# A change to a kernel

A Trainium2 kernel in raw Bass. Each change is traced through the code before it is run; then its result is given, and at the end why.

## The inputs

From the reference program:

~~~python
kernel_name = 'mk_macaron_d1_jaxref_r8_f735e7'
_drawn_inputs = setup_inputs
def setup_inputs(seed: int=0):
    np.random.seed(seed)
    _w = jnp.asarray
    def _L0_attn_setup():
        import jax, jax.numpy as jnp
        import numpy as np
        D_MODEL = 128
        N_HEADS = 16
        D_HEAD = D_MODEL // N_HEADS
        EPS = 1e-06
        B, N = (1, 256)
        def _phi(x):
            return jax.nn.elu(x) + 1.0
        def _split_heads(y, b, n):
            return y.reshape(b, n, N_HEADS, D_HEAD).transpose(0, 2, 1, 3)
        key = jax.random.key(seed)
        ks = jax.random.split(key, 10)
        s = 1.0 / np.sqrt(D_MODEL)
        return {'x': jax.random.normal(ks[0], (B, N, D_MODEL), dtype=jnp.float32), 'mask': jnp.tril(jnp.ones((N, N), dtype=bool)), 'Wq': jax.random.normal(ks[1], (D_MODEL, D_MODEL), dtype=jnp.float32) * s, 'bq': jax.random.normal(ks[2], (D_MODEL,), dtype=jnp.float32) * s, 'Wk': jax.random.normal(ks[3], (D_MODEL, D_MODEL), dtype=jnp.float32) * s, 'bk': jax.random.normal(ks[4], (D_MODEL,), dtype=jnp.float32) * s, 'Wv': jax.random.normal(ks[5], (D_MODEL, D_MODEL), dtype=jnp.float32) * s, 'bv': jax.random.normal(ks[6], (D_MODEL,), dtype=jnp.float32) * s, 'Wo': jax.random.normal(ks[7], (D_MODEL, D_MODEL), dtype=jnp.float32) * s, 'bo': jax.random.normal(ks[8], (D_MODEL,), dtype=jnp.float32) * s}
    _L0_attn_in = _L0_attn_setup()
    def _L0_ffn_setup():
        import jax, jax.numpy as jnp
        import numpy as np
        NUM_EXPERTS = 8
        TOP_K = 2
        B, S, D, DF = (4, 256, 128, 512)
        key = jax.random.key(seed)
        ks = jax.random.split(key, 5)
        scale_in = 1.0 / np.sqrt(D)
        scale_ff = 1.0 / np.sqrt(DF)
        return {'x': jax.random.normal(ks[0], (B, S, D), dtype=jnp.float32), 'Wg': jax.random.normal(ks[1], (D, NUM_EXPERTS), dtype=jnp.float32) * scale_in, 'W1': jax.random.normal(ks[2], (NUM_EXPERTS, D, DF), dtype=jnp.float32) * scale_in, 'b1': jnp.zeros((NUM_EXPERTS, DF), dtype=jnp.float32), 'W2': jax.random.normal(ks[3], (NUM_EXPERTS, DF, D), dtype=jnp.float32) * scale_ff, 'b2': jnp.zeros((NUM_EXPERTS, D), dtype=jnp.float32)}
    _L0_ffn_in = _L0_ffn_setup()
    _d = {'L0_attn_x': _L0_attn_in['x'], 'L0_attn_mask': _L0_attn_in['mask'], 'L0_attn_Wq': _L0_attn_in['Wq'], 'L0_attn_bq': _L0_attn_in['bq'], 'L0_attn_Wk': _L0_attn_in['Wk'], 'L0_attn_bk': _L0_attn_in['bk'], 'L0_attn_Wv': _L0_attn_in['Wv'], 'L0_attn_bv': _L0_attn_in['bv'], 'L0_attn_Wo': _L0_attn_in['Wo'], 'L0_attn_bo': _L0_attn_in['bo'], 'L0_ffn_Wg': _L0_ffn_in['Wg'], 'L0_ffn_W1': _L0_ffn_in['W1'], 'L0_ffn_b1': _L0_ffn_in['b1'], 'L0_ffn_W2': _L0_ffn_in['W2'], 'L0_ffn_b2': _L0_ffn_in['b2']}
    _x0 = _d['L0_attn_x']
    _d['L0_attn_x'] = jax.random.normal(jax.random.fold_in(jax.random.key(seed), 1), (1, 2048, 128), dtype=_x0.dtype)
    del _x0
    return _d
def setup_inputs(seed=0):
    import zlib
    import numpy as np
    out = dict(_drawn_inputs(seed))
    spreads = {'L0_ffn_b1': (0.0, 0.1), 'L0_ffn_b2': (0.0, 0.1)}
    factors = {'L0_attn_bq': 22.089, 'L0_attn_bk': 26.072, 'L0_attn_Wq': 3.116}
    for name, (base, spread) in spreads.items():
        noise = np.random.default_rng([zlib.crc32(name.encode()), seed]).standard_normal(out[name].shape)
        drawn = base * np.exp(spread * noise) if base else spread * noise
        out[name] = jnp.asarray(drawn.astype(out[name].dtype))
    for name, factor in factors.items():
        out[name] = (out[name] * factor).astype(out[name].dtype)
    return out
~~~

## The kernel

This version passes the check below. Parts that the changes do not touch are left out, as marked.

~~~python
from contextlib import ExitStack
import concourse.bass as bass
from concourse import mybir
F32 = mybir.dt.float32
F32R = mybir.dt.float32r
BF16 = mybir.dt.bfloat16
F16 = mybir.dt.float16
I32 = mybir.dt.int32
U32 = mybir.dt.uint32
ALU = mybir.AluOpType
ACT = mybir.ActivationFunctionType
AX = mybir.AxisListType
P = 128
RING = 3
def at_least(eng, sem, value):
    if isinstance(value, int) and value <= 0:
        return
    eng.wait_ge(sem, value)
def macaron_kernel(nc, x_d, xT_d, Wa, ba, Wg, W1b, W2, b2, out_d):
    D, T = xT_d.shape
    E, DF = W2.shape[0], W2.shape[1]
    H, DH = 16, D // 16
    NT = T // P
    FC = DF // P
    TOPK = 2
    NL = TOPK * T // P
    NS = NL + E - 1
    QD = 3 * D
    VE = DH + 1
    LN_EPS, ATT_EPS = 1e-5, 1e-6
    CH = 4
    WARM_GATE = (4, 5)
    ACT_NORMS = 11
    ACT_STORE = 2
    WARM_COUNTS, WARM_HOTS, WARM_INVERSE, WARM_EXPERTS, WARM_PREFIX = 8, 4, 4, 4, 8
    NC = NT // CH
    KT = TOPK * NT
    HOT_GROUPS = ((("v", 16, 24), ("v", 0, 8), ("v", 8, 16), ("v", 24, 29), ("v", 29, 32)),
                  (("a", 21, 26), ("v", 0, 8), ("v", 8, 15), ("a", 26, 32), ("v", 15, 19), ("v", 19, 21)))
    HOTS = [[(a, b) for who, a, b in g if who == "v"] for g in HOT_GROUPS]
    ACT_HOTS = [[(a, b) for who, a, b in g if who == "a"] for g in HOT_GROUPS]
    WEIGHTS = 6
    PLACES = 2
    TURNS = 2
    BEHIND = 1
    AHEAD = 4
    ACTS = 3
    ITEM_STEPS = 22
    LAG = 22
    LANDED = 4
    EARLY = T // P // 4 - 1
    assert D == P and NS % RING == 0 and WEIGHTS % RING == 0 and WEIGHTS % ACTS == 0 and T & (T - 1) == 0
    with ExitStack() as ctx:
        def sb(name, shape, dt=F32):
            return ctx.enter_context(nc.sbuf_tensor(name, shape, dt))
        def sem(name):
            return ctx.enter_context(nc.semaphore(name))
        banks = ctx.enter_context(nc.psum_tensor("banks", [P, 8, 512], F32))
        ident = sb("ident", [P, P])
        blank = sb("blank", [P, 4 * P], BF16)
        tri = sb("tri", [P, P])
        strict_bf = sb("strict_bf", [P, P], BF16)
        ones_bf = sb("ones_bf", [P, P], BF16)
        per_feature = sb("per_feature", [1, P])
        center = sb("center", [P, P])
        before = sb("before", [P, E, E])
        upto = sb("upto", [P, E, E])
        head_mask = sb("head_mask", [P, VE, H])
        slot_no = sb("slot_no", [P, NS])
        lane_no = sb("lane_no", [P, P], F16)
        token_no = sb("token_no", [P, NT, NL], F16)
        own_lane = sb("own_lane", [P, TOPK])
        w2 = sb("w2", [P, E * DF])
        w1b = sb("w1b", [P, WEIGHTS, DF + FC])
        b2_blk = sb("b2_blk", [P, CH * P])
        wg = sb("wg", [P, E])
        wg_mid = sb("wg_mid", [P, E + 1])
        w_attn = sb("w_attn", [P, QD + P + E])
        turned_w = sb("turned_w", [P, 2, P])
        gate_bo = sb("gate_bo", [P, E])
        x_gate = sb("x_gate", [P, NT, E])
        std_2 = sb("std_2", [P, NT])
        gate = sb("gate", [P, NT, E])
        bias = sb("bias", [1, QD + P])
        w_fold = sb("w_fold", [P, QD + E + P])
        x = sb("x", [P, NT, P])
        rows_sb = sb("rows_sb", [P, 2 * NT * P])
        xn = rows_sb[:, 0:NT * P].rearrange("p (t d) -> p t d", d=P)
        xnT = rows_sb[:, NT * P:]
        xgT = rows_sb
        neg_mean = sb("neg_mean", [P, NT])
        spread = sb("spread", [P, NT])
        stats = sb("stats", [P, NT, 6])
        m_sum = sb("m_sum", [P, NT])
        m_dif = sb("m_dif", [P, NT])
        v_sum = sb("v_sum", [P, NT])
        v_dif = sb("v_dif", [P, NT])
        mean = sb("mean", [P, NT])
        var = sb("var", [P, NT])
        std = sb("std", [P, NT])
        minus_half = sb("minus_half", [P, NT])
        rstd = sb("rstd", [P, NT])
        shift = sb("shift", [P, NT])
        halves_3 = sb("halves_3", [P, CH, 2])
        apart_3 = sb("apart_3", [P, CH])
        apart_quarter_3 = sb("apart_quarter_3", [P, CH])
        var_3 = sb("var_3", [P, CH])
        halves_scale = sb("halves_scale", [P, CH, 2])
        quarter = sb("quarter", [P, CH])
        eps = sb("eps", [P, CH])
        rstd_3 = sb("rstd_3", [P, NT])
        shift_3 = sb("shift_3", [P, NT])
        logit = sb("logit", [P, NT, E])
        beats = sb("beats", [P, NT, E, E - 1])
        rank = sb("rank", [P, NT, E])
        is_rank = sb("is_rank", [P, TOPK, NT, E])
        chosen = sb("chosen", [P, NT, E], BF16)
        below = sb("below", [P, E, E])
        start = sb("start", [P, E])
# ... lines 120 to 179 left out
        qT = sb("qT", [P, 2, P])
        kv = sb("kv", [P, 2, DH, P])
        state = sb("state", [P, H * VE])
        state_raw = sb("state_raw", [P, H * VE])
        terms = sb("terms", [P, VE, H, DH + 1])
        att_eps = sb("att_eps", [P, 1])
        local = sb("local", [P, VE, H])
        rden = sb("rden", [P, H])
        merged = sb("merged", [P, 2, P])
        mT = sb("mT", [P, 2, P])
        xn_rows = [nc.dram_tensor(f"xn_rows{f}", [T, D], F32).ap() for f in range(2)]
        y_rows = [nc.dram_tensor(f"y_rows{f}", [TOPK * T, D], F32).ap() for f in range(2)]
        x_in = [sem(f"x_in{c}") for c in range(NC)]
        wg_in, w2_in, b2_in, attn_in = map(sem, ("wg_in", "w2_in", "b2_in", "attn_in"))
        w1b_in = [sem(f"w1b_in{r}") for r in range(WEIGHTS)]
        experts_ready, expert_w_ready = sem("experts_ready"), sem("expert_w_ready")
        w_all_ready, w_allT_ps, w_allT_sb = map(
            sem, ("w_all_ready", "w_allT_ps", "w_allT_sb"))
        half_ready, diag_ready, mix_ps, x_mid = map(sem, ("half_ready", "diag_ready", "mix_ps", "x_mid"))
        const_step, consts, blank_ready = sem("const_step"), sem("consts"), sem("blank_ready")
        center_ready, fold_ps, fold_sb, bo_added = map(sem, ("center_ready", "fold_ps", "fold_sb", "bo_added"))
        shift_step = sem("shift_step")
        dve_step = sem("dve_step")
        spread_ready, std_ready, shift_ready = sem("spread_ready"), sem("std_ready"), sem("shift_ready")
        xT_in = [sem(f"xT_in{c}") for c in range(NC)]
        mean_ready, rstd_ready, mid_sb = sem("mean_ready"), sem("rstd_ready"), sem("mid_sb")
        xn_pool = sem("xn_pool")
        xn_ready, xn_stored = sem("xn_ready"), sem("xn_stored")
        xnT_ps, xnT_sb, logits_ps = sem("xnT_ps"), sem("xnT_sb"), sem("logits_ps")
        chosen_ready, counts_ps, before_ps = sem("chosen_ready"), sem("counts_ps"), sem("before_ps")
        stats_ready = sem("stats_ready")
        att_var, att_rstd, ln3_root, ln3_step, ln3_ready = map(
            sem, ("att_var", "att_rstd", "ln3_root", "ln3_step", "ln3_ready"))
        hi_ready, ranks_ready, gap_step = map(sem, ("hi_ready", "ranks_ready", "gap_step"))
        inter_ps = sem("inter_ps")
        turned_ps, turned_sb, gate_w_ps, gate_w_sb = map(sem, ("turned_ps", "turned_sb", "gate_w_ps", "gate_w_sb"))
        gate_sb = sem("gate_sb")
        val_ready, hot_ready, back_ps = sem("val_ready"), sem("hot_ready"), sem("back_ps")
        table_ready, pair_ready = sem("table_ready"), sem("pair_ready")
        lo_ready, off_ready, act_hot_ready = sem("lo_ready"), sem("off_ready"), sem("act_hot_ready")
        gap_ready, gap_exp_ready = sem("gap_ready"), sem("gap_exp_ready")
        gathered = [sem(f"gathered{n}") for n in range(NL)]
        scattered = [sem(f"scattered{r}") for r in range(LANDED)]
        last_ready, landed_ready = sem("last_ready"), sem("landed_ready")
        xg_ps, xg_sb, h_ps, h_gelu = map(sem, ("xg_ps", "xg_sb", "h_ps", "h_gelu"))
        y_ps, y_sb = map(sem, ("y_ps", "y_sb"))
        y_loaded = [sem(f"y_loaded{c}") for c in range(NC)]
        xa_sb, xa_ps, xaT_sb, qkv_ps = map(sem, ("xa_sb", "xa_ps", "xaT_sb", "qkv_ps"))
        neg_sb, exp_sb, v_sb, phi_sb = map(sem, ("neg_sb", "exp_sb", "v_sb", "phi_sb"))
        qT_ps, qT_sb, kv_sb, prefix_ps = map(sem, ("qT_ps", "qT_sb", "kv_sb", "prefix_ps"))
        state_ps, state_sb, raw_sb = map(sem, ("state_ps", "state_sb", "raw_sb"))
        prod_sb, local_sb, inter_sb, rden_sb = map(sem, ("prod_sb", "local_sb", "inter_sb", "rden_sb"))
        merged_sb, m_ps, mT_sb, proj_ps, x_attn = map(sem, ("merged_sb", "m_ps", "mT_sb", "proj_ps", "x_attn"))
        x_final, out_stored = sem("x_final"), sem("out_stored")
        item_step, tiles_ready, zeroed = sem("item_step"), sem("tiles_ready"), sem("zeroed")
        def xg_bank(n): return banks[:, n % TURNS, 0:P]
        def turned(i):
            return min(i + 3 + min(max(i, 0) // 3, AHEAD - 2), NL)
        def y_bank(r): return banks[:, 5 + r, 0:P]
        def h_bank(r): return banks[:, 2 + r, :]
        w_allT_bank = banks[:, 7, 0:P]
        def mix_bank(c): return banks[:, (1, 2, 0, 3)[c], :]
        PARTS = (((0, NT // 2), (NT // 2, NT)), ((0, NT - 2), (NT - 2, NT)))
        def logit_bank(k):
            return banks[:, (6, 0)[k], 0:NT * (E + 1)]
        def parts_done(f, k):
            return len(PARTS[0]) * f + k + 1
        before_bank = banks[:, 7, 0:NT * E]
        count_bank = banks[:, 1, 0:E]
        back_bank = banks[:, 0, 0:2 * NL]
        prefix_bank = banks[:, 0:3, 0:VE // 3 * P]
        qkv_bank = banks[:, 4, 0:QD + E]
        xa_bank, qT_bank = banks[:, 5, 0:P], banks[:, 5, P:2 * P]
        turned_bank, gate_w_bank = banks[:, 2, 0:2 * P], banks[:, 3, 0:2 * E]
        inter_bank = banks[:, 3, 0:H * VE]
        proj_bank, m_bank = banks[:, 6, 0:P + E], banks[:, 6, 2 * P:3 * P]
        state_bank = banks[:, 7, 0:H * VE]
        def uses(r, ring, n):
            return (n - 1 - r) // ring + 1
# ... lines 259 to 288 left out
                def stage(i, r):
                    e = sp.value_load(expert_i[P - 1:P, bass.ds(i, 1)], min_val=0, max_val=E - 1)
                    at_least(sp, h_gelu, base + i - WEIGHTS + 1)
                    sp.dma_start(w1b[:, r, :], W1b[bass.ds(e, 1), :, :].rearrange("a p n -> (a p) n")).then_inc(w1b_in[r], 16)
# ... lines 293 to 314 left out
        def _(pool):
# ... lines 316 to 360 left out
            def logit_gap(f):
                pool.wait_ge(ranks_ready, TOPK * (f + 1))
                both = logit[:, :, :].unsqueeze(1).to_broadcast([P, TOPK, NT, E])
                g.tensor_tensor(won[:, :, :, :], is_rank[:, :, :, :], both, ALU.mult).then_inc(gap_step, 1)
                pool.wait_ge(gap_step, 5 * f + 1)
# ... lines 366 to 387 left out
                def turned_for(f, n):
                    turns = 3 * n // 5 - 2
                    return NL * f + turns if turns > 0 else 0
                def gather(n):
                    g.indirect_dma_start(
                        out=xg[:, n, :], out_offset=None, in_=xn_rows[f][:, :],
                        in_offset=bass.IndirectOffsetOnAxis(ap=src_row[:, n:n + 1], axis=0),
                    ).then_inc(gathered[n], 16)
# ... lines 396 to 410 left out
            def reciprocal_root(k):
                a, b = k * CH, (k + 1) * CH
                pool.wait_ge(att_var, min(k, 1) + 1)
                g.tensor_tensor(rstd[:, a:b], var[:, a:b], minus_half[:, a:b], ALU.pow).then_inc(att_rstd, 1)
            ffn_moves(0)
            reciprocal_root(0)
            def outer(i):
                r = i % 2
                pool.wait_ge(phi_sb, i + 1)
                pool.wait_ge(v_sb, i + 1)
                at_least(pool, prefix_ps, i - 1)
                k4 = qk[:, r, P:2 * P].rearrange("p (h d) -> p h d", h=H).unsqueeze(1).to_broadcast([P, DH, H, DH])
                v4 = vx[:, r, 0:DH, :].unsqueeze(3).to_broadcast([P, DH, H, DH])
                o4 = kv[:, r, :, :].rearrange("p e (h d) -> p e h d", h=H)
                g.tensor_tensor(o4, k4, v4, ALU.mult).then_inc(kv_sb, 1)
# ... lines 426 to 440 left out
            def ln3_roots(b):
                t = b * CH
                pool.wait_ge(ln3_step, b * 7 + 7)
                g.tensor_tensor(rstd_3[:, t:t + CH], var_3[:, :], minus_half[:, 0:CH], ALU.pow).then_inc(ln3_root, 1)
                pool.wait_ge(ln3_root, b + 1)
                g.tensor_tensor(shift_3[:, t:t + CH], halves_3[:, :, 0], rstd_3[:, t:t + CH], ALU.mult).then_inc(ln3_ready, 1)
            def add_bo(j):
                pool.wait_ge(xa_sb, 2 * j + 2)
                x2 = x[:, 2 * j:2 * j + 2, :]
                g.tensor_tensor(x2, x2, w_fold[:, QD + E:].unsqueeze(1).to_broadcast([P, 2, P]), ALU.add).then_inc(bo_added, 1)
            def own_heads(i):
                pool.wait_ge(raw_sb, i + 1)
                pool.wait_ge(inter_ps, i + 1)
                g.tensor_tensor(state[:, :], state_raw[:, :], head_mask[:, :, :].rearrange("p e h -> p (e h)"),
                                ALU.mult).then_inc(state_sb, 1)
# ... lines 456 to 475 left out
        def _(act):
            s = nc.scalar
            def ffn(f):
                if f == 0:
                    act.wait_ge(center_ready, 1)
                    s.activation(warm[:, f, 2:3], eps[:, 0:1], ACT.Sqrt)
                    act.wait_ge(fold_ps, 1)
                    s.copy(wg_mid[:, 0:E], banks[:, 1, 0:E]).then_inc(mid_sb, 1)
                    for t in range(NT):
                        if t % CH == 0:
# ... lines 486 to 510 left out
                if f == 0:
                    act.wait_ge(fold_ps, 2)
                    s.copy(w_fold[:, 0:QD], banks[:, 4, 0:QD]).then_inc(fold_sb, 1)
                    s.copy(w_fold[:, QD:QD + E], wg_mid[:, 0:E]).then_inc(fold_sb, 1)
                    s.copy(w_fold[:, QD + E:], banks[:, 4, QD:]).then_inc(fold_sb, 1)
                s.activation(warm[:, f, 0:1], tri[:, 0:1], ACT.Exp)
                def rows(n):
                    act.wait_ge(xg_ps, NL * f + n + 1)
                    s.copy(xgT[:, n * P:(n + 1) * P], xg_bank(n)).then_inc(xg_sb, 1)
                def gap_weight():
                    act.wait_ge(gap_ready, f + 1)
                    s.activation(gap_exp[:, :], gap[:, :], ACT.Exp).then_inc(gap_exp_ready, 1)
                    s.activation(warm[:, f, 1:2], tri[:, 0:1], ACT.Gelu_apprx_tanh)
                base = NS * f
                gap_weight()
                if f == 0:
                    act.wait_ge(turned_ps, 2)
                    s.copy(turned_w[:, :, :].rearrange("p a n -> p (a n)"), turned_bank).then_inc(turned_sb, 1)
                    act.wait_ge(gate_w_ps, 2)
                    s.copy(w_attn[:, QD + P:], gate_w_bank[:, 0:E]).then_inc(gate_w_sb, 1)
                    s.copy(gate_bo[:, :], gate_w_bank[:, E:2 * E]).then_inc(gate_w_sb, 1)
                rows(0)
                def step(i):
                    for n in range(turned(i - 1), turned(i)):
                        rows(n)
                    act.wait_ge(h_ps, base + i + 1)
                    at_least(act, y_ps, base + i - ACTS + 1)
                    for c in range(FC):
                        ins = s.activation(h_act[:, i % ACTS, c * P:(c + 1) * P], h_bank(i % RING)[:, c * P:(c + 1) * P],
                                           ACT.Gelu_apprx_tanh, bias=w1b[:, i % WEIGHTS, DF + c:DF + c + 1])
                    ins.then_inc(h_gelu, 1)
                def weights(t):
                    s.activation(diag[:, t, :], ident[:, :], ACT.Copy, scale=half_w[:, 0, t:t + 1]).then_inc(diag_ready, 1)
                rows(1)
                step(0)
                act.wait_ge(w_allT_ps, f + 1)
                s.copy(w_allT[:, :], w_allT_bank).then_inc(w_allT_sb, 1)
                step(1)
                step(2)
# ... lines 550 to 554 left out
                    step(i)
                if f == 0:
                    s.activation(warm[:, f, 2:3], tri[:, 0:1], ACT.Exp)
            ffn(0)
            def norm_3(t):
                act.wait_ge(ln3_ready, t // CH + 1)
                s.activation(xn[:, t, :], x[:, t, :], ACT.Identity,
                             bias=shift_3[:, t:t + 1], scale=rstd_3[:, t:t + 1]).then_inc(xn_ready, 1)
            def norm(i):
                if i % CH == 0:
                    act.wait_ge(shift_ready, i // CH + 1)
                at_least(act, xa_ps, i - 1)
                s.activation(xa[:, i % 2, :], x[:, i, :], ACT.Identity,
                             bias=shift[:, i:i + 1], scale=rstd[:, i:i + 1]).then_inc(xa_sb, 1)
            def earlier(i):
                act.wait_ge(inter_ps, i + 1)
                at_least(act, local_sb, i)
                s.copy(terms[:, 0:DH, :, DH], inter_bank[:, 0:DH * H].rearrange("p (e h) -> p e h", h=H)).then_inc(inter_sb, 1)
                s.activation(terms[:, DH, :, DH], inter_bank[:, DH * H:], ACT.Identity, bias=att_eps[:, :]).then_inc(inter_sb, 1)
            def pre(i):
                r = i % 2
                act.wait_ge(xa_ps, i + 1)
                at_least(act, qkv_ps, i - 1)
                s.copy(xaT[:, r, :], xa_bank).then_inc(xaT_sb, 1)
                if i >= 2:
                    earlier(i - 2)
                act.wait_ge(qkv_ps, i + 1)
                at_least(act, exp_sb, i - 1)
                s.activation(neg[:, r, :], qkv_bank[:, 0:2 * P], ACT.Relu, scale=-1.0).then_inc(neg_sb, 1)
                at_least(act, kv_sb, i - 1)
                at_least(act, state_ps, i - 1)
                s.copy(vx[:, r, 0:DH, :], qkv_bank[:, 2 * P:QD].rearrange("p (h d) -> p d h", h=H)).then_inc(v_sb, 1)
                s.activation(x_gate[:, i, :], qkv_bank[:, QD:], ACT.Copy, scale=std_2[:, i:i + 1]).then_inc(gate_sb, 1)
                act.wait_ge(neg_sb, i + 1)
                at_least(act, phi_sb, i - 1)
                s.activation(expo[:, r, :], neg[:, r, :], ACT.Exp, scale=-1.0).then_inc(exp_sb, 1)
            def post(i):
                act.wait_ge(m_ps, i + 1)
                at_least(act, proj_ps, i - 1)
                s.copy(mT[:, i % 2, :], m_bank).then_inc(mT_sb, 1)
            act.wait_ge(consts, 16)
            norm(0)
            norm(1)
            pre(0)
            pre(1)
            norm(2)
            NORM_LAG = 2 * CH + 3
            for i in range(NT):
                act.wait_ge(qT_ps, i + 1)
                at_least(act, inter_ps, i - 1)
                s.copy(qT[:, i % 2, :], qT_bank).then_inc(qT_sb, 1)
                if i:
                    post(i - 1)
                if i + 2 < NT:
                    pre(i + 2)
                else:
                    earlier(i)
                if i + 1 < NT:
                    act.wait_ge(state_ps, i + 1)
                    at_least(act, state_sb, i)
                    s.copy(state_raw[:, :], state_bank).then_inc(raw_sb, 1)
                if i + 3 < NT:
                    norm(i + 3)
                if i >= NORM_LAG:
                    norm_3(i - NORM_LAG)
            post(NT - 1)
            for t in range(NT - NORM_LAG, NT):
                norm_3(t)
            ffn(1)
        @block.vector
        def _(dve):
            v = nc.vector
            steps = [0]
            def link(ins):
                steps[0] += 1
                ins.then_inc(dve_step, 1)
                dve.wait_ge(dve_step, steps[0])
            def variance(a, b, done):
                me, mo = stats[:, a:b, 1], stats[:, a:b, 4]
                v.tensor_tensor(m_sum[:, a:b], me, mo, ALU.add).then_inc(dve_step, 1)
                v.tensor_tensor(v_sum[:, a:b], stats[:, a:b, 2], stats[:, a:b, 5], ALU.add).then_inc(dve_step, 1)
                steps[0] += 2
                link(v.tensor_tensor(m_dif[:, a:b], me, mo, ALU.subtract))
                v.tensor_scalar(mean[:, a:b], m_sum[:, a:b], 0.5, None, ALU.mult).then_inc(dve_step, 1)
                steps[0] += 1
                link(v.scalar_tensor_tensor(out=v_dif[:, a:b], in0=m_dif[:, a:b], scalar=0.25, in1=m_dif[:, a:b],
                                            op0=ALU.mult, op1=ALU.mult))
                link(v.scalar_tensor_tensor(out=v_dif[:, a:b], in0=v_sum[:, a:b], scalar=1.0 / D, in1=v_dif[:, a:b],
                                            op0=ALU.mult, op1=ALU.add))
                v.tensor_scalar(var[:, a:b], v_dif[:, a:b], LN_EPS, None, ALU.add).then_inc(done, 1)
            def attention_shift(k):
                a, b = k * CH, (k + 1) * CH
                dve.wait_ge(att_rstd, k + 1)
                v.tensor_tensor(std_2[:, a:b], var[:, a:b], rstd[:, a:b], ALU.mult).then_inc(shift_step, 1)
                v.scalar_tensor_tensor(out=shift[:, a:b], in0=mean[:, a:b], scalar=-1.0, in1=rstd[:, a:b],
                                       op0=ALU.mult, op1=ALU.mult).then_inc(shift_step, 1)
                dve.wait_ge(shift_step, 2 * k + 2)
                v.tensor_scalar(shift[:, a:b], shift[:, a:b], 1.0, None, ALU.add).then_inc(shift_ready, 1)
            def gate_and_route(f):
                for k, (a, b) in enumerate(PARTS[f]):
                    n = b - a
                    if f == 0:
                        dve.wait_ge(logits_ps, k + 1)
                        raw = logit_bank(k).rearrange("p (t e) -> p t e", t=NT)
                        link(v.tensor_copy(logit[:, a:b, :], raw[:, a:b, 0:E]))
                    else:
                        dve.wait_ge(x_attn, 2 * b)
                        dve.wait_ge(gate_w_sb, 2)
                        link(v.tensor_tensor(logit[:, a:b, :], gate[:, a:b, :], gate_bo[:, :].unsqueeze(1).to_broadcast([P, n, E]), ALU.add))
                    if f == 0:
                        v.tensor_scalar(neg_mean[:, a:b], raw[:, a:b, E], -1.0, None, ALU.mult).then_inc(mean_ready, 1)
                    lg, bt = logit[:, a:b, :], beats[:, a:b, :, :]
                    h = E // 2
                    low, high = lg[:, :, 0:h], lg[:, :, h:E]
                    v.tensor_tensor(bt[:, :, h:E, 0:h], low.unsqueeze(2).to_broadcast([P, n, h, h]),
                                    high.unsqueeze(3).to_broadcast([P, n, h, h]), ALU.is_ge).then_inc(dve_step, 1)
                    v.tensor_tensor(bt[:, :, 0:h, 0:h], high.unsqueeze(2).to_broadcast([P, n, h, h]),
                                    low.unsqueeze(3).to_broadcast([P, n, h, h]), ALU.is_gt).then_inc(dve_step, 1)
                    for c in range(0, E, h):
                        low, high = lg[:, :, c:c + 2], lg[:, :, c + 2:c + 4]
                        v.tensor_tensor(bt[:, :, c + 2:c + 4, 4:6], low.unsqueeze(2).to_broadcast([P, n, 2, 2]),
                                        high.unsqueeze(3).to_broadcast([P, n, 2, 2]), ALU.is_ge).then_inc(dve_step, 1)
                        v.tensor_tensor(bt[:, :, c:c + 2, 4:6], high.unsqueeze(2).to_broadcast([P, n, 2, 2]),
                                        low.unsqueeze(3).to_broadcast([P, n, 2, 2]), ALU.is_gt).then_inc(dve_step, 1)
                    low, high = lg[:, :, 0:E:2], lg[:, :, 1:E:2]
                    v.tensor_tensor(bt[:, :, 1:E:2, 6], low, high, ALU.is_ge).then_inc(dve_step, 1)
                    v.tensor_tensor(bt[:, :, 0:E:2, 6], high, low, ALU.is_gt).then_inc(dve_step, 1)
                    steps[0] += 8
                    if f == 1 and k == 0:
                        residual(NT - 1)
                        moments(NT - 1)
                    dve.wait_ge(dve_step, steps[0])
                    link(v.tensor_reduce(rank[:, a:b, :], beats[:, a:b, :, :], AX.X, ALU.add))
                    v.tensor_scalar(chosen[:, a:b, :], rank[:, a:b, :], float(TOPK), None, ALU.is_lt).then_inc(chosen_ready, 1)
                for k in range(TOPK):
                    v.tensor_scalar(is_rank[:, k, :, :], rank[:, :, :], float(k), None, ALU.is_equal).then_inc(ranks_ready, 1)
                dve.wait_ge(ranks_ready, TOPK * (f + 1))
                if f == 0:
                    dve.wait_ge(consts, 16)
                dve.wait_ge(counts_ps, f + 1)
                link(v.tensor_tensor(below[:, :, :], before[:, :, :],
                                     count_bank.unsqueeze(1).to_broadcast([P, E, E]), ALU.mult))
                link(v.tensor_reduce(start[:, :], below[:, :, :], AX.X, ALU.add))
                dve.wait_ge(before_ps, f + 1)
                link(v.tensor_tensor(slot[:, :, :], before_bank.rearrange("p (t e) -> p t e", e=E),
                                     start[:, :].unsqueeze(1).to_broadcast([P, NT, E]), ALU.add))
                link(v.tensor_tensor(picked[:, :, :, :], is_rank[:, :, :, :],
                                     slot[:, :, :].unsqueeze(1).to_broadcast([P, TOPK, NT, E]), ALU.mult))
                with nc.allow_low_precision(reason="whole numbers below 2 ** 24, summed in float32"):
                    link(v.tensor_reduce(pos_i[:, :], picked[:, :, :, :].rearrange("p k t e -> p (k t) e"),
                                         AX.X, ALU.add))
                v.tensor_scalar(hi_i[:, :], pos_i[:, :], 7, None, ALU.logical_shift_right).then_inc(dve_step, 1)
                steps[0] += 1
                link(v.tensor_scalar(lo_i[:, :], pos_i[:, :], P - 1, None, ALU.bitwise_and))
                v.tensor_copy(lo_f[:, :], lo_i[:, :]).then_inc(lo_ready, 1)
                done = [ITEM_STEPS * f]
                def item(ins):
                    done[0] += 1
                    ins.then_inc(item_step, 1)
                def hot(k):
                    a, b = HOTS[f][k]
                    for q in range(a, b):
                        ins = v.tensor_scalar(lo_hot[:, q, :], lane_no[:, :], lo_f[:, q:q + 1], None, ALU.is_equal)
                    ins.then_inc(hot_ready, 1)
                half = [slice(k * NT, (k + 1) * NT) for k in range(TOPK)]
                for k in range(TOPK):
                    v.tensor_tensor(hi_val[:, half[k], 1, :], slot_no[:, 0:NL].unsqueeze(1).to_broadcast([P, NT, NL]),
                                    hi_i[:, half[k]].unsqueeze(2).to_broadcast([P, NT, NL]),
                                    ALU.is_equal).then_inc(hi_ready, 1)
                item(v.tensor_tensor(end[:, :], start[:, :], count_bank, ALU.add))
                item(v.tensor_scalar(some[:, :], count_bank, 0.0, float(P - 1), ALU.is_gt, ALU.mult))
                item(v.tensor_copy(start_i[:, :], start[:, :]))
                if f == 0:
                    dve.wait_ge(std_ready, 1)
                    link(v.reciprocal(rstd[:, :], std[:, :]))
                    v.tensor_tensor(shift[:, :], neg_mean[:, :], rstd[:, :], ALU.mult).then_inc(rstd_ready, 1)
                dve.wait_ge(hi_ready, 2 * f + 2)
# ... lines 732 to 752 left out
                item(v.tensor_tensor(below_items[:, :, :], upto[:, :, :],
                                     items[:, :].unsqueeze(1).to_broadcast([P, E, E]), ALU.mult))
                item(v.tensor_tensor(shared[:, :], items[:, 0:E - 1], tile_step[:, :], ALU.subtract))
                dve.wait_ge(back_ps, f + 1)
# ... lines 757 to 762 left out
                dve.wait_ge(item_step, done[0])
                item(v.tensor_tensor(past[:, :, :], slot_no[:, :].unsqueeze(2).to_broadcast([P, NS, E]),
                                     end_item[:, :].unsqueeze(1).to_broadcast([P, NS, E]), ALU.is_ge))
                dve.wait_ge(item_step, done[0])
                item(v.tensor_reduce(expert_no[:, :], past[:, :, :], AX.X, ALU.add))
# ... lines 768 to 773 left out
                item(v.tensor_tensor(past_shared[:, :, :], past[:, :, 0:E - 1],
                                     shared[:, :].unsqueeze(1).to_broadcast([P, NS, E - 1]), ALU.mult))
                dve.wait_ge(item_step, done[0])
                item(v.tensor_reduce(item_tile[:, :], past_shared[:, :, :], AX.X, ALU.add))
# ... lines 778 to 782 left out
                dve.wait_ge(gap_exp_ready, f + 1)
                link(v.tensor_scalar(gap_den[:, :], gap_exp[:, :], 1.0, 2.0, ALU.add, ALU.mult))
                link(v.reciprocal(half_w[:, 0, :], gap_den[:, :]))
                v.tensor_tensor(half_w[:, 1, :], half_w[:, 0, :], gap_exp[:, :], ALU.mult).then_inc(half_ready, 1)
                dve.wait_ge(half_ready, f + 1)
                link(v.tensor_tensor(w_pair[:, :, :, :], is_rank[:, :, :, :],
                                     half_w[:, :, :].unsqueeze(3).to_broadcast([P, TOPK, NT, E]), ALU.mult))
                v.tensor_tensor(w_all[:, :, :], w_pair[:, 0, :, :], w_pair[:, 1, :, :], ALU.add).then_inc(w_all_ready, 1)
                item(v.tensor_scalar(item_pos[:, :], item_tile[:, :], float(P), own_lane[:, 0:1], ALU.mult, ALU.add))
                dve.wait_ge(item_step, done[0])
                item(v.tensor_tensor(past_end[:, :, :], item_pos[:, :].unsqueeze(2).to_broadcast([P, NS, E]),
                                     end[:, :].unsqueeze(1).to_broadcast([P, NS, E]), ALU.is_ge))
                dve.wait_ge(item_step, done[0])
                item(v.tensor_reduce(lane_expert[:, :], past_end[:, :, :], AX.X, ALU.add))
# ... lines 797 to 802 left out
                dve.wait_ge(last_ready, 2 * f + 1)
                v.scalar_tensor_tensor(out=landed_sum[:, :, :], in0=last_slot[:, :].unsqueeze(2).to_broadcast([P, EARLY, LANDED]),
                                       scalar=float(T * TOPK * f), in1=residue[:, :, :], op0=ALU.add,
                                       op1=ALU.add).then_inc(last_ready, 1)
# ... lines 807 to 811 left out
                def clear(n):
                    v.tensor_tensor(y_sum[:, bass.ds(n * P, P)], blank[:, 0:P], blank[:, P:2 * P],
                                    ALU.add).then_inc(zeroed, 1)
                def output(i, r, more=True):
                    col = dve.value_load(place[P - 1:P, bass.ds(i, 1), 0], min_val=0, max_val=(NL - 1) * P)
                    dve.wait_ge(y_ps, base + i + 1)
                    dve.wait_ge(zeroed, NL * f + (min(i, NL - 1) if isinstance(i, int) else i) + 1)
                    at_least(dve, y_sb, base + i)
                    total = y_sum[:, bass.ds(col, P)]
                    v.scalar_tensor_tensor(out=total, in0=y_bank(r), scalar=own_item[:, bass.ds(i, 1)], in1=total,
                                           op0=ALU.mult, op1=ALU.add).then_inc(y_sb, 1)
                    if more:
                        clear(i + 1)
# ... lines 825 to 835 left out
            def phi(i):
                dve.wait_ge(exp_sb, i + 1)
                at_least(dve, local_sb, i - 1)
                at_least(dve, kv_sb, i - 1)
                at_least(dve, state_ps, i - 1)
                v.scalar_tensor_tensor(out=qk[:, i % 2, :], in0=qkv_bank[:, 0:2 * P], scalar=0.0, in1=expo[:, i % 2, :],
                                       op0=ALU.max, op1=ALU.add).then_inc(phi_sb, 1)
            def combine(f):
                def moments_2(c):
                    dve.wait_ge(x_mid, (c + 1) * CH)
                    for t in range(c * CH, (c + 1) * CH):
                        v.bn_stats(stats[:, t, :], x[:, t, :]).then_inc(stats_ready, 1)
# ... lines 848 to 862 left out
                        phi(0)
                if f == 0:
                    dve.wait_ge(stats_ready, NT)
                    variance(CH, NT, att_var)
            v.memset(blank[:, :], 0.0).then_inc(blank_ready, 1)
            gate_and_route(0)
            experts(0)
            combine(0)
            def attend(i):
                r = i % 2
                dve.wait_ge(prefix_ps, i + 1)
                at_least(dve, local_sb, i)
                q4 = qk[:, r, 0:P].rearrange("p (h d) -> p h d", h=H).unsqueeze(1).unsqueeze(1).to_broadcast([P, 3, VE // 3, H, DH])
                v.tensor_tensor(terms[:, :, :, 0:DH].rearrange("p (b e) h d -> p b e h d", b=3),
                                prefix_bank.rearrange("p b (e h d) -> p b e h d", h=H, d=DH), q4, ALU.mult).then_inc(prod_sb, 1)
                dve.wait_ge(prod_sb, i + 1)
                dve.wait_ge(inter_sb, 2 * i + 2)
                at_least(dve, merged_sb, i)
                v.tensor_reduce(local[:, :, :].rearrange("p e h -> p (e h)"),
                                terms[:, :, :, :].rearrange("p e h d -> p (e h) d"), AX.X, ALU.add).then_inc(local_sb, 1)
                if i:
                    residual(i - 1)
                dve.wait_ge(local_sb, i + 1)
                v.reciprocal(rden[:, :], local[:, DH, :]).then_inc(rden_sb, 1)
                if i:
                    moments(i - 1)
                dve.wait_ge(rden_sb, i + 1)
                at_least(dve, m_ps, i - 1)
                v.tensor_tensor(merged[:, r, :].rearrange("p (h d) -> p d h", h=H), local[:, 0:DH, :],
                                rden[:, :].unsqueeze(1).to_broadcast([P, DH, H]), ALU.mult).then_inc(merged_sb, 1)
                if i + 1 < NC:
                    attention_shift(i + 1)
            def residual(i):
                dve.wait_ge(bo_added, i // 2 + 1)
                dve.wait_ge(proj_ps, i + 1)
                v.tensor_tensor(x[:, i, :], proj_bank[:, 0:P], x[:, i, :], ALU.add).then_inc(x_attn, 1)
                dve.wait_ge(gate_sb, i + 1)
                v.tensor_tensor(gate[:, i, :], proj_bank[:, P:], x_gate[:, i, :], ALU.add).then_inc(x_attn, 1)
            def moments(i):
                dve.wait_ge(x_attn, 2 * i + 1)
                v.bn_stats(stats[:, i, :], x[:, i, :]).then_inc(stats_ready, 1)
            for i in range(NT):
                if i + 1 < NT:
                    phi(i + 1)
                attend(i)
            gate_and_route(1)
            experts(1)
            combine(1)
        @block.tensor
        def _(pe):
            mm = nc.tensor.matmul
            def keep_warm(n, bank=6):
                for _ in range(n):
                    mm(banks[:, bank, :], blank[:, 0:P], blank[:, :], start=True, stop=True)
            pe.wait_ge(blank_ready, 1)
            keep_warm(WARM_GATE[0])
            def gate():
                def logits(k):
                    a, b = PARTS[0][k]
                    for t in range(a, b):
                        if t % CH == 0:
                            pe.wait_ge(xT_in[t // CH], 16)
                        last = mm(logit_bank(k)[:, t * (E + 1):(t + 1) * (E + 1)], xnT[:, t * P:(t + 1) * P],
                                  wg_mid[:, :], start=True, stop=True)
                    last.then_inc(logits_ps, 1)
                pe.wait_ge(center_ready, 1)
                pe.wait_ge(wg_in, 16)
                mm(banks[:, 1, 0:E], center[:, :], wg[:, :], start=True, stop=True).then_inc(fold_ps, 1)
                keep_warm(WARM_GATE[1])
                pe.wait_ge(mid_sb, 2)
                logits(0)
                logits(1)
                pe.wait_ge(consts, 16)
            def fold():
                pe.wait_ge(attn_in, 16 * 2)
                mm(banks[:, 4, 0:QD], per_feature[:, :], bias[:, 0:QD], start=True, stop=False)
                mm(banks[:, 4, 0:QD], center[:, :], w_attn[:, 0:QD], start=False, stop=True)
                mm(banks[:, 4, QD:], tri[0:1, :], bias[:, QD:], start=True, stop=True).then_inc(fold_ps, 1)
            def route(f):
                for k, (a, b) in enumerate(PARTS[f]):
# ... lines 943 to 947 left out
                    for t in range(a, min(b, NT - 1)):
                        left = NT - 1 - t
                        mm(before_bank[:, (t + 1) * E:], ones_bf[:, :],
                           chosen[:, t, :].unsqueeze(1).to_broadcast([P, left, E]), start=(t == 0),
                           stop=False, skip_group_check=True)
                mm(before_bank, strict_bf[:, :], chosen[:, :, :].rearrange("p t e -> p (t e)"),
# ... lines 954 to 979 left out
            def mix(f, c):
                pe.wait_ge(y_loaded[c], 16 * (f + 1))
                for t in range(c * CH, (c + 1) * CH):
                    last = mm(mix_bank(c)[:, (t % CH) * P:(t % CH + 1) * P], diag[:, t, :], y_back[:, t, 0, :],
                              start=False, stop=True, skip_group_check=True)
                last.then_inc(mix_ps, 1)
            def experts(f):
# ... lines 987 to 989 left out
                def places(i):
                    n = min(PLACES, NS - i)
                    _, v = nc.values_load_multi_w_load_instructions(
                        place[P - 1:P, i:i + n, :].rearrange("p i a -> p (i a)"), engines=[mybir.EngineType.PE],
                        min_val=0, max_val=(NL - 1) * P,
                        skip_runtime_bounds_check_because="the table is clamped where it is written")
                    for k in range(i == 0, n):
                        at[i + k] = v[2 * k], nc.s_assert_within(v[2 * k + 1], 0, (E - 1) * DF, skip_runtime_bounds_check_because="the table is clamped where it is written")
                at = {0: (0, 0)}
                def hidden(i):
                    r, q = i % RING, i % WEIGHTS
                    pe.wait_ge(w1b_in[q], 16 * (i // WEIGHTS + 1 + uses(q, WEIGHTS, NS) * f))
                    pe.wait_ge(xg_sb, NL * f + min(i, NL - 1) + 1)
                    at_least(pe, h_gelu, base + i - RING + 1)
                    for c in range(FC):
                        last = mm(h_bank(r)[:, c * P:(c + 1) * P], w1b[:, q, c * P:(c + 1) * P], xgT[:, bass.ds(at[i][0], P)],
                                  start=True, stop=True)
                    last.then_inc(h_ps, 1)
                def output(i):
                    col, r, a = at[i][1], i % RING, i % ACTS
                    pe.wait_ge(h_gelu, base + i + 1)
                    at_least(pe, y_sb, base + i - RING + 1)
                    for c in range(FC):
                        last = mm(y_bank(r), h_act[:, a, c * P:(c + 1) * P], w2[:, bass.ds(col + c * P, P)],
                                  start=(c == 0), stop=(c == FC - 1))
                    last.then_inc(y_ps, 1)
                def transposed_rows(n):
                    pe.wait_ge(gathered[n], 16 * (f + 1))
                    at_least(pe, xg_sb, NL * f + n - TURNS + 1)
                    pe.transpose(xg_bank(n), xg[:, n, :], ident[:, :]).then_inc(xg_ps, 1)
                def step(i):
                    for n in range(turned(i - 1), turned(i)):
                        transposed_rows(n)
                    if i + 1 < NS:
                        hidden(i + 1)
                    if i + 2 < NS and (i + 2) % PLACES == 0:
                        places(i + 2)
                    if i >= BEHIND:
                        output(i - BEHIND)
# ... lines 1029 to 1037 left out
                def mix_bias(c):
                    rows = slice(c * CH * E, (c + 1) * CH * E)
                    mm(mix_bank(c), w_allT[rows, :], b2_blk[rows, :], start=True, stop=False, skip_group_check=True)
                def mix_start(c):
                    for t in range(c * CH, (c + 1) * CH):
                        mm(mix_bank(c)[:, (t % CH) * P:(t % CH + 1) * P], ident[:, :], x[:, t, :],
                           start=False, stop=False, skip_group_check=True)
                step(0)
                pe.wait_ge(w_all_ready, f + 1)
                pe.transpose(w_allT_bank, w_all[:, :, :].rearrange("p t e -> p (t e)"), ident[:, :]).then_inc(w_allT_ps, 1)
                step(1)
                step(2)
                pe.wait_ge(w_allT_sb, f + 1)
                for i in range(3, NS):
                    step(i)
                for i in range(NS - BEHIND, NS):
                    output(i)
                if f == 0:
                    pe.wait_ge(b2_in, 16)
                for c in range(NC):
                    mix_bias(c)
                mix_start(0)
                pe.wait_ge(diag_ready, NT * (f + 1))
                for c in range(1, NC):
                    mix_start(c)
                    mix(f, c - 1)
            gate()
            route(0)
            experts(0)
            wqkv = w_fold[:, 0:QD + E]
            def turn_x(i):
                pe.wait_ge(xa_sb, i + 1)
                at_least(pe, xaT_sb, i)
                at_least(pe, qT_sb, i - 1)
                pe.transpose(xa_bank, xa[:, i % 2, :], ident[:, :]).then_inc(xa_ps, 1)
            def project(i):
                at_least(pe, phi_sb, i)
                at_least(pe, exp_sb, i)
                pe.wait_ge(xaT_sb, i + 1)
                mm(qkv_bank, xaT[:, i % 2, :], wqkv, start=True, stop=True).then_inc(qkv_ps, 1)
            def turn_m(i):
                pe.wait_ge(merged_sb, i + 1)
                at_least(pe, x_attn, 2 * i)
                pe.transpose(m_bank, merged[:, i % 2, :], ident[:, :]).then_inc(m_ps, 1)
            def out_proj(i):
                pe.wait_ge(mT_sb, i + 1)
                mm(proj_bank, mT[:, i % 2, :], w_attn[:, QD:], start=True, stop=True).then_inc(proj_ps, 1)
            def attn(i):
                r = i % 2
                lead = i + 2 < NT
                pe.wait_ge(phi_sb, i + 1)
                pe.wait_ge(xaT_sb, min(i + 2, NT))
                pe.transpose(qT_bank, qk[:, r, 0:P], ident[:, :]).then_inc(qT_ps, 1)
                if i == 0:
                    keep_warm(WARM_PREFIX)
                    pe.wait_ge(x_mid, NT)
                pe.wait_ge(kv_sb, i + 1)
                at_least(pe, prod_sb, i)
                n = VE // 3
                for b in range(2):
                    mm(prefix_bank[:, b, :], tri[:, :], kv[:, r, b * n:(b + 1) * n, :].rearrange("p e n -> p (e n)"),
                       start=True, stop=True)
                mm(prefix_bank[:, 2, 0:2 * P], tri[:, :], kv[:, r, 2 * n:, :].rearrange("p e n -> p (e n)"),
                   start=True, stop=True)
                mm(prefix_bank[:, 2, 2 * P:], tri[:, :], qk[:, r, P:2 * P], start=True, stop=True).then_inc(prefix_ps, 1)
                if i:
                    turn_m(i - 1)
                if lead:
                    turn_x(i + 2)
                pe.wait_ge(qT_sb, i + 1)
                if i:
                    pe.wait_ge(state_sb, i)
                at_least(pe, inter_sb, 2 * i)
                mm(inter_bank, qT[:, r, :], state[:, :], start=True, stop=True).then_inc(inter_ps, 1)
                if i:
                    out_proj(i - 1)
                if lead:
                    project(i + 2)
                if i + 1 < NT:
# ... lines 1117 to 1131 left out
_INS = ['x_tiles', 'x_T', 'W_attn', 'b_attn', 'L0_ffn_Wg', 'W1b', 'L0_ffn_W2', 'b2_blk']
def kernel(**inputs):
# ... lines 1134 to 1139 left out
    E, D, DF = W1.shape
    inputs['W1b'] = _np.concatenate([W1, b1.reshape(E, DF // P, P).transpose(0, 2, 1)], axis=2)
    x, b2 = _np.asarray(inputs['L0_attn_x']), _np.asarray(inputs['L0_ffn_b2'])
    NT, CH = x.shape[1] // P, P // (4 * E)
# ... lines 1144 to 1152 left out
    for name in _INS:
        a = _np.ascontiguousarray(inputs[name])
        arrays[f"in_{name}"] = a
        args.append(nc.dram_tensor(f"in_{name}", a.shape, _mybir.dt.from_np(a.dtype), kind="ExternalInput").ap())
    shape = inputs['L0_attn_x'].shape
    out = nc.dram_tensor("out_0", shape, _mybir.dt.float32, kind="ExternalOutput").ap()
# ... lines 1159 to 1162 left out
~~~

## The check

Each version is built for the chip and then run in the instruction-level simulator with its race detector on. The run must end, and the outputs must be finite and agree with the reference within bounds. A version can fail by a data race, a semaphore race, a deadlock, NaN or inf, wrong values, a read of memory that it has not written, or a refusal by the build. The simulator fills memory that was never written with NaN and refuses most reads of bytes that still belong to an earlier tile.

## Change 1, to the kernel above

~~~diff
--- before.py
+++ after.py
@@ -80,7 +80,7 @@
         gate_bo = sb("gate_bo", [P, E])
         x_gate = sb("x_gate", [P, NT, E])
         std_2 = sb("std_2", [P, NT])
-        gate = sb("gate", [P, NT, E])
+        o_gate = sb("o_gate", [P, NT, E])
         bias = sb("bias", [1, QD + P])
         w_fold = sb("w_fold", [P, QD + E + P])
         x = sb("x", [P, NT, P])
@@ -213,7 +213,7 @@
         hi_ready, ranks_ready, gap_step = map(sem, ("hi_ready", "ranks_ready", "gap_step"))
         inter_ps = sem("inter_ps")
         turned_ps, turned_sb, gate_w_ps, gate_w_sb = map(sem, ("turned_ps", "turned_sb", "gate_w_ps", "gate_w_sb"))
-        gate_sb = sem("gate_sb")
+        gate_sb, o_gate_sb = sem("gate_sb"), sem("o_gate_sb")
         val_ready, hot_ready, back_ps = sem("val_ready"), sem("hot_ready"), sem("back_ps")
         table_ready, pair_ready = sem("table_ready"), sem("pair_ready")
         lo_ready, off_ready, act_hot_ready = sem("lo_ready"), sem("off_ready"), sem("act_hot_ready")
@@ -588,6 +588,9 @@
                 act.wait_ge(neg_sb, i + 1)
                 at_least(act, phi_sb, i - 1)
                 s.activation(expo[:, r, :], neg[:, r, :], ACT.Exp, scale=-1.0).then_inc(exp_sb, 1)
+            def gate_part(i):
+                act.wait_ge(proj_ps, i + 1)
+                s.copy(o_gate[:, i, :], proj_bank[:, P:]).then_inc(o_gate_sb, 1)
             def post(i):
                 act.wait_ge(m_ps, i + 1)
                 at_least(act, proj_ps, i - 1)
@@ -609,6 +612,8 @@
                     pre(i + 2)
                 else:
                     earlier(i)
+                if i:
+                    gate_part(i - 1)
                 if i + 1 < NT:
                     act.wait_ge(state_ps, i + 1)
                     at_least(act, state_sb, i)
@@ -618,6 +623,7 @@
                 if i >= NORM_LAG:
                     norm_3(i - NORM_LAG)
             post(NT - 1)
+            gate_part(NT - 1)
             for t in range(NT - NORM_LAG, NT):
                 norm_3(t)
             ffn(1)
@@ -658,9 +664,12 @@
                         raw = logit_bank(k).rearrange("p (t e) -> p t e", t=NT)
                         link(v.tensor_copy(logit[:, a:b, :], raw[:, a:b, 0:E]))
                     else:
-                        dve.wait_ge(x_attn, 2 * b)
-                        dve.wait_ge(gate_w_sb, 2)
-                        link(v.tensor_tensor(logit[:, a:b, :], gate[:, a:b, :], gate_bo[:, :].unsqueeze(1).to_broadcast([P, n, E]), ALU.add))
+                        if k == 0:
+                            dve.wait_ge(gate_sb, NT)
+                            dve.wait_ge(gate_w_sb, 2)
+                            link(v.tensor_tensor(x_gate[:, :, :], x_gate[:, :, :], gate_bo[:, :].unsqueeze(1).to_broadcast([P, NT, E]), ALU.add))
+                        dve.wait_ge(o_gate_sb, b)
+                        link(v.tensor_tensor(logit[:, a:b, :], o_gate[:, a:b, :], x_gate[:, a:b, :], ALU.add))
                     if f == 0:
                         v.tensor_scalar(neg_mean[:, a:b], raw[:, a:b, E], -1.0, None, ALU.mult).then_inc(mean_ready, 1)
                     lg, bt = logit[:, a:b, :], beats[:, a:b, :, :]
@@ -896,10 +905,8 @@
                 dve.wait_ge(bo_added, i // 2 + 1)
                 dve.wait_ge(proj_ps, i + 1)
                 v.tensor_tensor(x[:, i, :], proj_bank[:, 0:P], x[:, i, :], ALU.add).then_inc(x_attn, 1)
-                dve.wait_ge(gate_sb, i + 1)
-                v.tensor_tensor(gate[:, i, :], proj_bank[:, P:], x_gate[:, i, :], ALU.add).then_inc(x_attn, 1)
             def moments(i):
-                dve.wait_ge(x_attn, 2 * i + 1)
+                dve.wait_ge(x_attn, i + 1)
                 v.bn_stats(stats[:, i, :], x[:, i, :]).then_inc(stats_ready, 1)
             for i in range(NT):
                 if i + 1 < NT:
@@ -1077,7 +1084,8 @@
                 mm(qkv_bank, xaT[:, i % 2, :], wqkv, start=True, stop=True).then_inc(qkv_ps, 1)
             def turn_m(i):
                 pe.wait_ge(merged_sb, i + 1)
-                at_least(pe, x_attn, 2 * i)
+                at_least(pe, x_attn, i)
+                at_least(pe, o_gate_sb, i)
                 pe.transpose(m_bank, merged[:, i % 2, :], ident[:, :]).then_inc(m_ps, 1)
             def out_proj(i):
                 pe.wait_ge(mT_sb, i + 1)
~~~

### Trace

1. The hunks, in order.
- H1: SBUF `gate` [P, NT, E] is renamed `o_gate`, same shape.
- H2: new semaphore `o_gate_sb`.
- H3: new ScalarE `gate_part(i)`: waits `proj_ps >= i+1`, copies `proj_bank[:, P:]` (PSUM bank 6) into `o_gate[:, i, :]`, increments `o_gate_sb`.
- H4: `gate_part(i - 1)` is called in the ScalarE loop after `pre(i + 2)`/`earlier(i)`.
- H5: `gate_part(NT - 1)` is called after `post(NT - 1)`.
- H6: `gate_and_route(1)`: the waits become `gate_sb >= NT`, `gate_w_sb >= 2`, `o_gate_sb >= b`; `x_gate += gate_bo` in place; `logit = o_gate + x_gate`. The wait `x_attn >= 2*b` goes.
- H7: `residual` loses its second add and its `gate_sb` wait; `x_attn` counts 1 per tile; `moments` waits `i + 1`.
- H8: `turn_m` waits `x_attn >= i` and `o_gate_sb >= i`.

2. Numbers. T = 2048, NT = 16, E = 8, CH = 4, `PARTS[1] = ((0, 14), (14, 16))`. `proj_bank = banks[:, 6, 0:136]` and `m_bank = banks[:, 6, 256:384]`: both lie in bank 6, on all 128 partitions.

3. H1. Does anything still read `gate` as a buffer? Both printed users (in `residual` and `gate_and_route`) are removed. The TensorE function `def gate():` is local to its block. A ScalarE copy from fp32 PSUM to fp32 SBUF is legal. Space is unchanged.

4. H3 against VectorE on bank 6. After `out_proj(i)` increments `proj_ps` to i+1, bank 6 has two readers:
- VectorE `residual(i)`: `dve.wait_ge(proj_ps, i + 1)`, then reads `proj_bank[:, 0:P]`.
- ScalarE `gate_part(i)`: `act.wait_ge(proj_ps, i + 1)`, then reads `proj_bank[:, P:]`.

In the old code both reads were on VectorE, one after the other. Does any line order the two readers now?

Tile 0, VectorE: `residual(0)` sits in `attend(1)`, behind `prefix_ps >= 2`, `prod_sb >= 2`, `inter_sb >= 4`, `bo_added >= 1` and `proj_ps >= 1`. `inter_sb >= 4` comes from `earlier(1)`, called in `pre(3)` at ScalarE trip i = 1. `gate_part(0)` comes after `pre(3)` in that same trip. So this wait ties VectorE to a ScalarE point before `gate_part(0)`, not after it. VectorE waits on `o_gate_sb` only in `gate_and_route(1)`.

Tile 0, ScalarE: before `gate_part(0)` come the waits of trip 1: `qT_ps >= 2`, `m_ps >= 1`, then in `pre(3)`: `xa_ps >= 4`, `inter_ps >= 2`, `local_sb >= 1`, `qkv_ps >= 4`, `kv_sb >= 2`, `state_ps >= 2`, `phi_sb >= 2`.
- The VectorE stream is phi(1), attend(0), phi(2), attend(1) (holding `residual(0)`).
- `qkv_ps >= 4` is `project(3)`, which needs `phi_sb >= 3`, that is phi(2), issued before attend(1).
- `m_ps >= 1` needs `merged_sb >= 1`, from attend(0).
- `local_sb >= 1` is attend(0).
- The VectorE semaphores that TensorE waits on in front of `project(3)` in `attn(1)` are `phi_sb >= 2`, `prod_sb >= 1`, `merged_sb >= 1`, `x_attn >= 0`: phi(1), attend(0) or nothing.

None of these reaches `x_attn >= 1`. The first wait on it by another engine is `turn_m(1)` in `attn(2)`, which also waits for `o_gate_sb >= 1`, so it lies behind both reads and orders neither against the other.

Middle trip, tile 7: `residual(7)` in attend(8) needs `inter_sb >= 18` from `earlier(8)` in `pre(10)`, ScalarE trip 8, ahead of `gate_part(7)`. ScalarE knows phi(9) through `qkv_ps >= 11` and attend(7), not attend(8)'s residual. The gap is the same.

Last tile, 15: `gate_part(15)` follows `post(15)` and waits `proj_ps >= 16`. `residual(15)` is in `gate_and_route(1)` at k = 0, behind `o_gate_sb >= 14` only, then `proj_ps >= 16`. Both are released by the same increment.

The Trainium skill, "PSUM — Partial Sum Buffer", states that two different engines on one bank × quadrant collide, a ScalarE read with a VectorE read included, even on disjoint columns; the hardware does not arbitrate, and the guard has to be by bank. The two reads share bank 6 and all four quadrants with no ordering edge on any tile. This is a PSUM bank conflict, first open at tile 0.

5. H8, TensorE writes to bank 6. `turn_m(i)` writes `m_bank` after `x_attn >= i` (`residual(i-1)` done) and `o_gate_sb >= i` (`gate_part(i-1)` done), so the transpose misses both readers. `out_proj(i)` overwrites `proj_bank` after `mT_sb >= i+1`; that copy waited on `m_ps >= i+1`, which followed both waits. VectorE `residual(i)` against ScalarE `post(i)`'s read of `m_bank`: `proj_ps >= i+1` follows `mT_sb >= i+1`. Against `post(i+1)`: `m_ps >= i+2` follows `x_attn >= i+1`. These all close.

6. Deadlock? `gate_part(i-1)` in ScalarE trip i needs `out_proj(i-1)` in `attn(i)`, which needs `mT_sb >= i` from `post(i-1)` earlier in trip i, and precedes `project(i+2)`, already awaited in `pre(i+2)`. `turn_m(i)` in `attn(i+1)` needs `gate_part(i-1)` from trip i. No cycle there. In the tail, `o_gate_sb >= 14` is met in trip 14. For k = 1, `o_gate_sb >= 16` needs `turn_m(15)`, which needs `x_attn >= 15` (`residual(14)` in attend(15)), `o_gate_sb >= 15` (trip 15) and `merged_sb >= 16`; all precede the wait. The tail calls of `turn_m(15)` and `out_proj(15)` are in left-out lines 1117 to 1131.

7. H7, counts. `x_attn` now ends at 16, and `moments(i)` waits for i+1, the add to `x[:, i, :]`. Whether a left-out part (ln3_moments, route) waits on `x_attn` with the old doubled count cannot be read from the printed lines.

8. H6, values and order. The old sum was (proj + x_gate) + gate_bo; the new one is proj + (x_gate + gate_bo), differing only in rounding. `gate_sb` reaches 16 after `pre(15)`, so all of `x_gate` is written before the in-place add, and `link` orders that add before the `logit` add. `o_gate[:, 0:14]` is written by `gate_part(0..13)` before `o_gate_sb >= 14`, and tiles 14 and 15 before 16. The dropped `x_attn >= 2*b` wait guarded `gate`, which no longer exists; `logit`'s earlier GpSimd reader from f = 0 is ordered by `gap_exp_ready` long before. Bank 6 after the tail is next written in `route(1)` (`keep_warm`), behind `chosen_ready`, which follows `o_gate_sb >= 16`.

9. Weighing. Counts, values and the TensorE side of bank 6 hold. The one fault is step 4: ScalarE's copy of `proj_bank[:, P:]` and VectorE's read of `proj_bank[:, 0:P]` are unordered in the same bank, on every tile and every schedule, first at tile 0. The forecast is a failure by a PSUM bank conflict; the remaining doubt is whether the detector flags a read against a read on disjoint columns.

Verdict before the run: it fails with a data race (chance of passing: 24 in 100).

### Result

The version failed with a data race.

~~~text
PsumBankConflict: PSUM bank conflict (core 0): Activation READ(banks) and the earlier DVE READ(banks) both use PSUM bank 6, partitions 0-31, and nothing orders them: the earlier instruction is DVE instruction #241 and engine Activation is only synchronized with DVE instructions through #238.
Prior Instruction I-3688 : DVE TensorTensor wait:S[proj_ps]>=1 out=[dt.float32@x_set:[[2048, 128], [1, 128]]] in=[dt.float32@banks_set+3072:[[4096, 128], [1, 128]], dt.float32@x_set:[[2048, 128], [1, 128]]] op=AluOpType.add  update:S[x_attn]++1
Current Instruction I-2159 : ACT TensorCopy wait:S[proj_ps]>=1 out=[dt.float32@o_gate_set:[[128, 128], [1, 8]]] in=[dt.float32@banks_set+3200:[[4096, 128], [1, 8]]]  update:S[o_gate_sb]++1
~~~

## Trying a fix

Step 4 found this: DVE instruction #241 (I-3688) is `residual(0)` and I-2159 is `gate_part(0)`, both released by `proj_ps` >= 1 on bank 6, while Activation knows DVE only through #238. The two reads need one order on every tile; a wait in `residual` supplies it.

~~~diff
--- before.py
+++ after.py
@@ -905,4 +905,5 @@
                 dve.wait_ge(bo_added, i // 2 + 1)
                 dve.wait_ge(proj_ps, i + 1)
+                dve.wait_ge(o_gate_sb, i + 1)
                 v.tensor_tensor(x[:, i, :], proj_bank[:, 0:P], x[:, i, :], ALU.add).then_inc(x_attn, 1)
             def moments(i):
~~~

`residual(i)` now reads bank 6 only after `gate_part(i)`, in the tail too, so `x_attn` also covers ScalarE's read. No cycle appears: `pre(i + 3)` and `out_proj(i)` need phi(i+2) and attend(i), both ahead of `residual(i)` in VectorE order, and `turn_m(15)` needs only `residual(14)`. What remains is an unprinted wait on the old doubled `x_attn` count, or an unprinted cycle; passing is likelier. Chance of passing: 82 in 100.

The patched version passed the check.

The run confirms the new wait, a cure in the simulator; the patched version was not run on a chip. It gives up VectorE's freedom to reach `residual(i)`'s add before ScalarE's copy, and keeps the moved gate read. The forecast's "`turn_m(15)` needs only `residual(14)`" is false: it also waits for `merged_sb >= 16` and `o_gate_sb >= 15`. Its doubts about unprinted lines did not come true in this run.

## Why change 1 failed

The rule comes from the Trainium skill, "PSUM — Partial Sum Buffer": two engines may not be on one bank × quadrant at once, a read against a read on disjoint columns included. In the original kernel both reads of `proj_bank` stood on VectorE's one queue, so no second engine read `proj_bank`.

By that page a chip is harmed when the two reads overlap: `PSUM_COLLISION`, status 1004, and mostly wrong data for the readers (not run on a chip).

The trace in hindsight. The forecast was right, and step 4 decided it. The result settles the doubt of step 9: the detector does flag a read against a read on disjoint columns. Steps 6 and 7 rested on left-out lines (the tail `turn_m(15)`/`out_proj(15)`, other waits on `x_attn`); the patched version keeps those counts and ends, which closes them for the simulator. Step 8's claims about `logit`'s GpSimd reader and bank 6's next writer rested on left-out parts of `logit_gap` and `route`; the passing run reported no race there. Step 8's "`chosen_ready`, which follows `o_gate_sb >= 16`" holds only for the increment at k = 1; the one at k = 0 comes after `o_gate_sb >= 14`.

To carry over. When a PSUM read moves from VectorE to ScalarE, list every other engine's access to that bank in the same 32-partition quadrants, reads on other columns included, and find a semaphore edge, direct or through other engines, that orders the moved read against each of them; a shared wait on the producing matmul orders neither against the other.
